# A change to a kernel

A Trainium2 kernel in raw Bass. Each change is traced through the code before it is run; then its result is given, and at the end why.

## The inputs

From the reference program:

~~~python
kernel_name = 'mk_cond_resid_d1_seqx_r4_8c6c49'
_drawn_inputs = setup_inputs
def setup_inputs(seed: int=0):
    np.random.seed(seed)
    _w = jnp.asarray
    def _rec_inputs():
        import jax
        import jax.numpy as jnp
        _rk = jax.random.key(seed)
        x = -0.0002928 + 1 * jax.random.normal(jax.random.fold_in(_rk, 1), (64, 64, 256), jnp.float32)
        _lenS = 64 - jax.random.randint(jax.random.fold_in(_rk, 7), (64,), 0, max(1, 64 // 4) + 1, jnp.int32)
        _lenS2 = 64 - jax.random.randint(jax.random.fold_in(_rk, 8), (64,), 0, max(1, 64 // 4) + 1, jnp.int32)
        cond_256 = -0.106481 + 1.03144 * jax.random.normal(jax.random.fold_in(_rk, 11), (64, 64), jnp.float32)
        return (x, cond_256)
    x, cond_256 = _rec_inputs()
    def _L0_cond_setup():
        import jax, jax.numpy as jnp
        import numpy as np
        TOP_K = 2
        EPS = 1e-06
        B, S, H, G, E, M = (2, 512, 256, 64, 8, 512)
        key = jax.random.key(seed)
        ks = jax.random.split(key, 16)
        s_h = 1.0 / np.sqrt(H)
        s_g = 1.0 / np.sqrt(G)
        s_m = 1.0 / np.sqrt(M)
        return {'x': jax.random.normal(ks[0], (B, S, H), jnp.float32), 'genre_embed': jax.random.normal(ks[1], (B, 1, G), jnp.float32), 'rms_w': jnp.ones((H,), jnp.float32), 'wg_W': jax.random.normal(ks[2], (H, E), jnp.float32) * s_h, 'wg_b': jnp.zeros((E,), jnp.float32), 'gg_W': jax.random.normal(ks[3], (G, E), jnp.float32) * s_g, 'gg_b': jnp.zeros((E,), jnp.float32), 'W1': jax.random.normal(ks[4], (E, H, M), jnp.float32) * s_h, 'b1': jnp.zeros((E, M), jnp.float32), 'W2': jax.random.normal(ks[5], (E, M, M), jnp.float32) * s_m, 'b2': jnp.zeros((E, M), jnp.float32), 'W3': jax.random.normal(ks[6], (E, M, H), jnp.float32) * s_m, 'b3': jnp.zeros((E, H), jnp.float32)}
    _L0_cond_all = _L0_cond_setup()
    _L0_cond_in = {k: v for k, v in _L0_cond_all.items() if k in ('rms_w', 'wg_W', 'wg_b', 'gg_W', 'gg_b', 'W1', 'b1', 'W2', 'b2', 'W3', 'b3')}
    del _L0_cond_all
    return {'x': x, 'cond_256': cond_256, 'L0_cond_rms_w': _L0_cond_in['rms_w'], 'L0_cond_wg_W': _L0_cond_in['wg_W'], 'L0_cond_wg_b': _L0_cond_in['wg_b'], 'L0_cond_gg_W': _L0_cond_in['gg_W'], 'L0_cond_gg_b': _L0_cond_in['gg_b'], 'L0_cond_W1': _L0_cond_in['W1'], 'L0_cond_b1': _L0_cond_in['b1'], 'L0_cond_W2': _L0_cond_in['W2'], 'L0_cond_b2': _L0_cond_in['b2'], 'L0_cond_W3': _L0_cond_in['W3'], 'L0_cond_b3': _L0_cond_in['b3']}
def setup_inputs(seed=0):
    import zlib
    import numpy as np
    out = dict(_drawn_inputs(seed))
    spreads = {'L0_cond_rms_w': (1.0, 0.2),
     'L0_cond_wg_b': (0.0, 0.1),
     'L0_cond_gg_b': (0.0, 0.1),
     'L0_cond_b1': (0.0, 0.32),
     'L0_cond_b2': (0.0, 0.1),
     'L0_cond_b3': (0.0, 0.1)}
    factors = {}
    for name, (base, spread) in spreads.items():
        noise = np.random.default_rng([zlib.crc32(name.encode()), seed]).standard_normal(out[name].shape)
        drawn = base * np.exp(spread * noise) if base else spread * noise
        out[name] = jnp.asarray(drawn.astype(out[name].dtype))
    for name, factor in factors.items():
        out[name] = (out[name] * factor).astype(out[name].dtype)
    return out
~~~

## The kernel

This version passes the check below. Parts that the changes do not touch are left out, as marked.

~~~python
from contextlib import ExitStack
import concourse.bass as bass
from concourse import mybir
ALU = mybir.AluOpType
ACT = mybir.ActivationFunctionType
AX = mybir.AxisListType
RED = bass.bass_isa.ReduceOp
F32 = mybir.dt.float32
F16 = mybir.dt.float16
I32 = mybir.dt.int32
U32 = mybir.dt.uint32
P = 128
E = 8
H = 256
M = 512
N = 4096
J = N // P
G = 64
KH = H // P
KM = M // P
T = 256
SUB = T // P
TILES = (2 * N - E) // T + E
COLS = TILES * SUB
MAXT = N // T
RING = 3
GROUPS = TILES // RING
assert TILES % RING == 0
CHUNK = 2048
CHUNKS = 2 * E
WE = 2 * CHUNK
W1_AT, W3_AT, W2_AT = 0, KH * M, KH * M + KM * H
STAGES = 3
PRM = 12 + H
TOP_LOG = 15
WSCALE = float(2.0 ** 14)
EPS = 1e-6
FAR = 1 << 20
BATCH = 8
HALF = CHUNK // 2
EARLY = 8
FILL = 10
LATE = {i: FILL + i for i in range(CHUNKS - FILL)}
PEELED = 3 * RING
assert EARLY % 2 == 0 and FILL == EARLY + 2 and len(LATE) < PEELED
assert all(2 * e + 1 < FILL or 2 * e + 1 - FILL <= e - 2 for e in range(E))
GUEST = {3: ("hi", 6), 4: ("hi", 5), 5: ("lo", 5), 6: ("lo", 6)}
FIRST_STAGED = STAGES + len(GUEST)
SUMS_AFTER_BATCH = {2: 2, 5: 3}
OUT_AT = (2, 2, 2, 3, 4, 5, 6, 7)
WARM_START = 24
BIAS, MANT = 127, 23
VARIANCES_AT = (1, 2, 3, 4)
XT = 4
Q4 = J // 4
def build_moe(nc, x, small_in, cond_in, weights, b3, out):
    with ExitStack() as ctx:
        def sb(name, shape, dt):
            return ctx.enter_context(nc.sbuf_tensor(name, shape, dt))
        def sem(name):
            return ctx.enter_context(nc.semaphore(name))
        w_hi = sb("w_hi", [P, E * WE], F16)
        w_lo = sb("w_lo", [P, E * WE], F16)
        stage = sb("stage", [P, STAGES, CHUNK], F32)
        prm = sb("prm", [P, E, PRM], F32)
        area = sb("area", [P, J * H], F32)
        ident = sb("ident", [P, P], F32)
        tab_from = sb("tab_from", [P, COLS], I32)
# ... lines 69 to 71 left out
        cfrom = sb("cfrom", [P, RING, SUB], I32)
# ... lines 73 to 87 left out
        ssq = sb("ssq", [P, J], F32)
        var = sb("var", [P, J], F32)[:, :]
        rstd = sb("rstd", [P, J], F32)[:, :]
        wsq = sb("wsq", [P, E, 3], F32)
        fsq = sb("fsq", [P, E, 3], F32)
        ones32 = sb("ones32", [P, P], F32)
        act_bias = sb("act_bias", [P, 2], F32)
        expo = sb("expo", [P, E, 5], I32)
        scale = sb("scale", [P, E, 5], F32)
        inv_scale = sb("inv_scale", [P, E, 5], F32)
        bound = sb("bound", [P, E, 2], F32)
# ... lines 99 to 114 left out
        def take(cols):
            at[0] += cols
            return area[:, at[0] - cols:at[0]]
# ... lines 118 to 124 left out
        x_sb = area[:, :].rearrange("p (j h) -> p j h", j=J)
# ... lines 126 to 144 left out
        hot_r = take(BATCH * T).bitcast(F16).rearrange("p (r n c) -> p r n c", r=2, n=BATCH)
        hot_q = take(3 * BATCH * TILES).bitcast(F16).rearrange("p (r n v c) -> p r n v c", r=2, n=BATCH, v=3)
        assert at[0] <= J * H
        def chunk_scale(q, a):
            which = 2 if q % 2 else a
            return scale[:, q // 2, which:which + 1]
        def unread(first, n):
            return w_lo[:, first:first + n].bitcast(mybir.dt.bfloat16)
        xT = w_hi[:, E * WE - XT * 4 * 2 * P:].bitcast(F32).rearrange("p (r c) -> p r c", r=XT)
        gates_t = w_lo[0:E, 3 * WE:3 * WE + 2 * N].bitcast(F32)
        def staged(q):
            if q in GUEST:
                part, e = GUEST[q]
                return (w_hi if part == "hi" else w_lo)[:, e * WE:(e + 1) * WE].bitcast(F32)
            return stage[:, slot_of(q), :]
        def slot_of(q):
            return q if q < STAGES else (q - FIRST_STAGED) % STAGES
        def turn_of(q):
            return 1 if q < STAGES else 2 + (q - FIRST_STAGED) // STAGES
        def ej(ap):
            return ap.rearrange("p (e j) -> p e j", e=E)
        def je(ap):
            return ap.rearrange("p (e j) -> p j e", e=E)
        def by_half(table):
            return table[:, :].rearrange("p (t u) -> p u t", u=SUB)
# ... lines 170 to 173 left out
        bank = [ctx.enter_context(nc.psum_tensor(f"bank{b}", [P, 512], F32)) for b in range(8)]
        ps_gate, ps_genre = bank[6][:, 0:E * J], bank[7][:, 0:E]
        ps_sums, ps_whole = bank[7][:, 16:19], bank[7][:, 32:48]
# ... lines 177 to 184 left out
        s_w = [sem(f"s_w{c}") for c in range(STAGES)]
        s_out0 = sem("s_out0")
# ... lines 187 to 191 left out
        s_gmm = sem("s_gmm")
        s_gts = sem("s_gts")
        s_gate = sem("s_gate")
        s_ssq = sem("s_ssq")
# ... lines 196 to 198 left out
        s_wsq = sem("s_wsq")
        s_sum = sem("s_sum")
        s_act = sem("s_act")
        s_whole = sem("s_whole")
        s_pool = sem("s_pool")
        s_wsc = sem("s_wsc")
        s_whi = sem("s_whi")
        s_low_p = sem("s_low_p")
        s_low_v = sem("s_low_v")
        s_dve = sem("s_dve")
        s_diff = sem("s_diff")
        s_exp = sem("s_exp")
# ... lines 211 to 218 left out
        s_own = sem("s_own")
        s_idx = sem("s_idx")
        s_prm = sem("s_prm")
# ... lines 222 to 235 left out
        s_y32 = sem("s_y32")
        s_y = sem("s_y")
        s_add = sem("s_add")
        def by_gpsimd(q):
            return q < EARLY
        def lows(q):
            by_pool = 2 * min(q + 1, EARLY)
            return by_pool, 2 * (q + 1) - by_pool
        def wait_staged(engine, q):
            if q in GUEST:
                engine.wait_ge(s_guest[q - STAGES], 16)
            else:
                engine.wait_ge(s_w[slot_of(q)], 16 * turn_of(q))
        def wait_lows(engine, q):
            by_pool, by_dve = lows(q)
            engine.wait_ge(s_low_p, by_pool)
            if by_dve:
                engine.wait_ge(s_low_v, by_dve)
        block = ctx.enter_context(nc.Block())
        @block.sync
        def _(sp):
            for c in range(Q4):
                js = J // Q4
                if c == 1:
                    sp.dma_start(packed[:, :], small_in).then_inc(s_small, 16)
                sp.dma_start(area[:, c * js * H:(c + 1) * js * H],
                             x.rearrange("(p j) h -> p (j h)", p=P)[:, c * js * H:(c + 1) * js * H])\
                  .then_inc(s_x[c], 16)
            for q in range(CHUNKS):
                if q in GUEST:
                    if q == 6:
                        sp.wait_ge(s_ssq, J)
                    sp.dma_start(staged(q), weights[q]).then_inc(s_guest[q - STAGES], 16)
                else:
                    if q >= FIRST_STAGED:
                        wait_lows(sp, q - FIRST_STAGED if q < FIRST_STAGED + STAGES else q - STAGES)
                    sp.dma_start(staged(q), weights[q]).then_inc(s_w[slot_of(q)], 16)
                if q == STAGES - 1:
                    sp.dma_start(prm[:, :, 12:PRM], b3.unsqueeze(0).to_broadcast([P, E, H])).then_inc(s_b3, 16)
                for n, after in enumerate(OUT_AT):
                    if after == q:
                        rows = slice(n * N // len(OUT_AT), (n + 1) * N // len(OUT_AT))
                        sp.dma_start(out[rows, :], x[rows, :]).then_inc(s_out0, 16)
        @block.gpsimd
        def _(pool):
            chain = [0]
            def link(ins):
                chain[0] += 1
                ins.then_inc(s_pool, 1)
                pool.wait_ge(s_pool, chain[0])
# ... lines 286 to 302 left out
            def power_of_two(to, exponent, square):
                link(pool.tensor_scalar(exponent, square.bitcast(I32), -0.5 * 2.0 ** -MANT, 1.5 * BIAS,
                                        ALU.mult, ALU.add))
                return pool.tensor_scalar(to.bitcast(I32), exponent, float(TOP_LOG), 2.0 ** MANT, ALU.add, ALU.mult)
            def inverse(to, exponent):
                return pool.tensor_scalar(to.bitcast(I32), exponent, -2.0 ** MANT,
                                          (2.0 * BIAS - TOP_LOG) * 2.0 ** MANT, ALU.mult, ALU.add)
# ... lines 310 to 315 left out
            def parameters(first, n):
                es = slice(first, first + n)
                one, two = bound[:, es, 0], bound[:, es, 1]
                w1_sq, w2_sq = fsq[:, es, 0], fsq[:, es, 2]
                pool.wait_ge(s_wsc, first + n)
                link(pool.tensor_scalar(one, w1_sq, xmax4, None, ALU.mult))
                link(pool.tensor_tensor(one, one, whole[:, es], ALU.add))
                link(pool.tensor_tensor(two, one, w2_sq, ALU.mult))
                link(pool.tensor_tensor(two, two, whole[:, E + first:E + first + n], ALU.add))
                link(power_of_two(scale[:, es, 3:5], expo[:, es, 3:5], bound[:, es, :]))
                link(inverse(inv_scale[:, es, :], expo[:, es, :]))
                c1, c2, c3 = (prm[:, es, c] for c in range(3))
                s1, s3, s2, sh1, sh2 = (scale[:, es, c] for c in range(5))
                inv_s1, inv_s3, inv_s2, inv_sh1, inv_sh2 = (inv_scale[:, es, c] for c in range(5))
                pool.tensor_scalar(c1, sh1, inv_sx, None, ALU.mult)
                pool.tensor_tensor(c2, sh2, inv_sh1, ALU.mult)
                pool.tensor_tensor(c3, inv_sh2, inv_s3, ALU.mult)
                for at, sh in ((4, sh1), (8, sh2)):
                    bias = prm[:, es, at:at + 4]
                    link(pool.tensor_tensor(bias, bias, sh.unsqueeze(2).to_broadcast([P, n, 4]), ALU.mult))
                pool.tensor_tensor(c1, c1, inv_s1, ALU.mult)
                return pool.tensor_tensor(c2, c2, inv_s2, ALU.mult)
            def low_parts(q):
                for a in range(2):
                    at_w = q * CHUNK + a * HALF
                    pool.wait_ge(s_whi, 2 * q + a + 1)
                    pool.tensor_tensor(w_lo[:, at_w:at_w + HALF], staged(q)[:, a * HALF:(a + 1) * HALF],
                                       w_hi[:, at_w:at_w + HALF], ALU.subtract).then_inc(s_low_p, 1)
            def inverse_rms(c):
                pool.wait_ge(s_var, c + 1)
                js = slice(c * J // 4, (c + 1) * J // 4)
                pool.tensor_tensor(rstd[:, js], var[:, js], halves[:, js], ALU.pow).then_inc(s_pow, 1)
# ... lines 348 to 352 left out
            link(power_of_two(sx, xexpo, xmax_all))
            link(inverse(inv_sx, xexpo))
            pool.memset(prm[:, :, 3:4], 0.0).then_inc(s_sx, 1)
            for q in range(4):
                low_parts(q)
            pool.wait_ge(s_whole, 1)
            parameters(0, 2)
            for q in range(4, EARLY):
                low_parts(q)
            parameters(2, 2)
            def copy_columns(to, table, i, signal):
                pool.tensor_copy(to, table[:, bass.ds(i * SUB, SUB)]).then_inc(signal, 1)
            def gather(i, s, copied):
                pool.wait_ge(s_idx, copied)
                pool.sem_inc(s_own, 1)
                for u in range(SUB):
                    pool.indirect_dma_start(
                        out=xg[:, s, u, :], out_offset=None, in_=x,
                        in_offset=bass.IndirectOffsetOnAxis(ap=cfrom[:, s, u:u + 1].bitcast(U32), axis=0),
                    ).then_inc(s_xg[s], 16)
            def copy_parameters(i, s):
                e = pool.value_load(etile[0:1, bass.ds(i, 1)], min_val=0, max_val=E - 1)
                pool.tensor_copy(cprm[:, s, :], prm[:, :, :].rearrange("p e c -> p (e c)")
                                 [:, bass.ds(e * PRM, PRM)]).then_inc(s_prm, 1)
            def add_rows(i, s):
                for u in range(SUB):
                    pool.indirect_dma_start(
                        out=out, out_offset=bass.IndirectOffsetOnAxis(ap=cto[:, s, u:u + 1].bitcast(U32), axis=0),
                        in_=yb[:, s, u, :], in_offset=None, bounds_check=N - 1, oob_is_err=False,
                        compute_op=ALU.add,
                    ).then_inc(s_add, 16)
            def step(i, s, first=False, late=None, next2=True, next3=True):
                s2 = (s + 2) % RING
                copy_columns(cto[:, s, :], tab_to, i, s_idx)
                if next3:
                    pool.wait_ge(s_xp, i + 1)
                    copy_columns(cfrom[:, s, :], tab_from, i + 3, s_idx)
                    gather(i + 3, s, RING + 2 * i + 2)
                else:
                    last = TILES - RING
                    pool.wait_ge(s_idx, RING + 2 * last + (i - last) + 1)
                if late is not None and late % 2:
                    link(parameters(late // 2, 1))
                if next2:
                    copy_parameters(i + 2, s2)
                pool.wait_ge(s_y, 2 * i + 3)
                pool.sem_inc(s_own, 1)
                if not first:
                    pool.wait_ge(s_add, i * SUB * 16)
                    pool.sem_inc(s_own, 1)
                if next2:
                    copy_columns(cw[:, s2, :], tab_w, i + 2, s_cw)
                add_rows(i, s)
            pool.wait_ge(s_from, 1)
            for i in range(RING):
                copy_columns(cfrom[:, i, :], tab_from, i, s_idx)
                gather(i, i, i + 1)
            pool.wait_ge(s_tab, 1)
            pool.wait_ge(s_b3, 16)
            for i in range(2):
                copy_parameters(i, i)
                copy_columns(cw[:, i, :], tab_w, i, s_cw)
            link(parameters(EARLY // 2, 1))
            pool.wait_ge(s_out0, len(OUT_AT) * 16)
            for i in range(PEELED):
                step(i, i % RING, first=(i == 0), late=LATE.get(i))
            with pool.Fori(PEELED // RING, GROUPS - 1, 1) as g:
                for s in range(RING):
                    step(g * RING + s, s)
# ... lines 422 to 426 left out
        def _(act):
            act.dma_start(cond_g[:, :], cond_in).then_inc(s_small, 16)
            for j in range(J):
                if j % 4 == 0:
                    act.wait_ge(s_x[j // 4], 16)
                act.activation(unread(E * WE - (J - j) * H, H), x_sb[:, j, :], ACT.Square,
                               accum_out=ssq[:, j:j + 1]).then_inc(s_ssq, 1)
            chain = [0]
            def link(ins):
                chain[0] += 1
                ins.then_inc(s_act, 1)
                act.wait_ge(s_act, chain[0])
            def squares(q):
                wait_staged(act, q)
                if q % 2:
                    act.activation(unread(q * CHUNK, CHUNK), staged(q), ACT.Square,
                                   accum_out=wsq[:, q // 2, 2:3]).then_inc(s_wsq, 1)
                else:
                    for a in range(2):
                        act.activation(unread(q * CHUNK + a * HALF, HALF),
                                       staged(q)[:, a * HALF:(a + 1) * HALF], ACT.Square,
                                       accum_out=wsq[:, q // 2, a:a + 1]).then_inc(s_wsq, 1)
            def weight_scales(e):
                act.wait_ge(s_sum, e + 1)
                if e == 0:
                    act.activation(whole, ps_whole, ACT.Copy).then_inc(s_whole, 1)
                act.activation(fsq[:, e, :], ps_sums, ACT.Copy)
                link(act.activation(expo[:, e, 0:3], ps_sums.bitcast(I32), ACT.Identity,
                                    scale=-0.5 * 2.0 ** -MANT, bias=act_bias[:, 0:1]))
                link(act.activation(scale[:, e, 0:3].bitcast(I32), expo[:, e, 0:3], ACT.Identity,
                                    scale=2.0 ** MANT, bias=act_bias[:, 1:2]))
                act.sem_inc(s_wsc, 1)
            def high_parts(q):
                for a in range(2):
                    half = staged(q)[:, a * HALF:(a + 1) * HALF]
                    ins = act.activation(w_hi[:, q * CHUNK + a * HALF:q * CHUNK + (a + 1) * HALF], half, ACT.Copy,
                                         scale=chunk_scale(q, a))
                    if by_gpsimd(q):
                        ins = act.activation(half, half, ACT.Copy, scale=chunk_scale(q, a))
                    ins.then_inc(s_whi, 1)
            act.wait_ge(s_const, 8)
            for q in range(4):
                squares(q)
            for e in range(EARLY // 2):
                weight_scales(e)
                high_parts(2 * e)
                high_parts(2 * e + 1)
                if e == 0:
                    act.wait_ge(s_diff, 1)
                    act.activation(ex, cand_ex, ACT.Exp).then_inc(s_exp, 1)
                if 2 * e + 4 < FILL:
                    squares(2 * e + 4)
                    squares(2 * e + 5)
            weight_scales(EARLY // 2)
            def x_high(i):
                act.wait_ge(s_xp, i + 1)
                act.activation(xt_hi, ps_x[:, :], ACT.Copy, scale=sx).then_inc(s_xhi, 1)
            def activate(i, slot, layer):
                if layer == 0:
                    act.wait_ge(s_prm, i + 1)
                done, signal, to = ((s_l1, s_h1f, h1_32), (s_l2, s_h2f, h2_32))[layer]
                for b in range(2):
                    act.wait_ge(done, 2 * i + b + 1)
                    for a in range(2):
                        m = 2 * b + a
                        act.activation(to[:, m * T:(m + 1) * T], ps_h[layer][b][:, a * T:(a + 1) * T], ACT.Relu,
                                       bias=cprm[:, slot, 4 + 4 * layer + m:5 + 4 * layer + m],
                                       scale=cprm[:, slot, layer:layer + 1]).then_inc(signal, 1)
            def weigh(i, slot):
                act.wait_ge(s_y32, i + 2)
                act.wait_ge(s_cw, i + 1)
                for u in range(SUB):
                    act.activation(yb[:, slot, u, :], y32[:, u * H:(u + 1) * H], ACT.Copy,
                                   scale=cw[:, slot, u:u + 1]).then_inc(s_y, 1)
            def step(i, s, late=None, next1=True, next2=True):
                activate(i, s, 1)
                if next1:
                    activate(i + 1, (s + 1) % RING, 0)
                if next2:
                    x_high(i + 2)
                if late is not None:
                    late_chunk(late)
                weigh(i, s)
            def late_chunk(q):
                if q % 2 == 0:
                    weight_scales(q // 2)
                high_parts(q)
                if q + 2 < CHUNKS:
                    squares(q + 2)
            act.wait_ge(s_tab, 1)
            act.wait_ge(s_sx, 1)
            act.sem_inc(s_y, 1)
            x_high(0)
            high_parts(EARLY)
            squares(EARLY + 2)
            activate(0, 0, 0)
            x_high(1)
            high_parts(EARLY + 1)
            squares(EARLY + 3)
            for i in range(PEELED):
                step(i, i % RING, late=LATE.get(i))
            with act.Fori(PEELED // RING, GROUPS - 1, 1) as g:
                for s in range(RING):
                    step(g * RING + s, s)
# ... lines 531 to 534 left out
        def _(dve):
            chain = [0]
            def link(ins):
                chain[0] += 1
                ins.then_inc(s_dve, 1)
                dve.wait_ge(s_dve, chain[0])
            def low_parts(q):
                for a in range(2):
                    at_w = q * CHUNK + a * HALF
                    dve.wait_ge(s_whi, 2 * q + a + 1)
                    dve.scalar_tensor_tensor(
                        w_lo[:, at_w:at_w + HALF], staged(q)[:, a * HALF:(a + 1) * HALF],
                        chunk_scale(q, a), w_hi[:, at_w:at_w + HALF], ALU.mult, ALU.subtract)\
                        .then_inc(s_low_v, 1)
            dve.memset(ones8, 1.0)
            link(dve.memset(restart[:, :], 1.0))
            link(dve.memset(ej(restart[:, :])[:, :, 0:1], 0.0))
# ... lines 552 to 576 left out
                link(dve.tensor_tensor(rstd, rstd, rms_tmp, ALU.mult))
            def gates_out(jq):
                dve.wait_ge(s_gmm, 2 * jq + 2)
                dve.tensor_copy(gates_t[:, jq * 4 * P:(jq + 1) * 4 * P], bank[4 + jq % 2][0:E, :]).then_inc(s_gts, 1)
            for jq in range(Q4):
                for k in range(KH):
                    u = KH * jq + k
# ... lines 584 to 672 left out
            link(dve.tensor_copy(wsum, inv[:, :, 2, :]))
            link(dve.tensor_tensor(wsum, wsum, inv[:, :, 1, :], ALU.add))
            dve.tensor_scalar(by_half(tab_w), wsum, 1.0 / WSCALE, None, ALU.mult).then_inc(s_tab, 1)
            def x_low(i):
                dve.wait_ge(s_xhi, i + 1)
                dve.scalar_tensor_tensor(xt_lo, ps_x[:, :], sx, xt_hi, ALU.mult, ALU.subtract).then_inc(s_xs, 1)
            def split(i, layer):
                full, half_done, signal = ((s_h1f, s_h1h, s_h1), (s_h2f, s_h2h, s_h2))[layer]
                h, hi, lo = ((h1_32, h1_hi, h1_lo), (h2_32, h2_hi, h2_lo))[layer]
                for b in range(2):
                    cols = slice(b * 2 * T, (b + 1) * 2 * T)
                    dve.wait_ge(full, 4 * i + 2 * b + 2)
                    dve.tensor_copy(hi[:, cols], h[:, cols]).then_inc(half_done, 1)
                    dve.wait_ge(half_done, 2 * i + b + 1)
                    dve.tensor_tensor(lo[:, cols], h[:, cols], hi[:, cols], ALU.subtract).then_inc(signal, 1)
            def finish(i, slot):
                dve.wait_ge(s_l3, i + 1)
                dve.wait_ge(s_y, 2 * i + 1)
                dve.scalar_tensor_tensor(
                    y32.rearrange("p (u h) -> p u h", u=SUB), ps_y[:, :].rearrange("p (u h) -> p u h", u=SUB),
                    cprm[:, slot, 2:3], cprm[:, slot, 12:PRM].unsqueeze(1).to_broadcast([P, SUB, H]),
                    ALU.mult, ALU.add).then_inc(s_y32, 1)
            def step(i, s, late=None, next1=True, next2=True):
                split(i, 1)
                if next1:
                    split(i + 1, 0)
                if next2:
                    x_low(i + 2)
                if late is not None:
                    low_parts(late)
                finish(i, s)
            dve.wait_ge(s_sx, 1)
            dve.sem_inc(s_y32, 1)
            x_low(0)
            low_parts(EARLY)
            split(0, 0)
            x_low(1)
            low_parts(EARLY + 1)
            for i in range(PEELED):
                step(i, i % RING, late=LATE.get(i))
            with dve.Fori(PEELED // RING, GROUPS - 1, 1) as g:
                for s in range(RING):
                    step(g * RING + s, s)
# ... lines 716 to 719 left out
        def _(pe):
            def keep_busy(n, operand):
                for _ in range(n):
                    nc.tensor.matmul(bank[7][:, 0:operand.shape[-1]], operand[:, 0:P], operand, start=True, stop=True)
# ... lines 724 to 733 left out
            def gates(jq):
                if jq >= 2:
                    pe.wait_ge(s_gts, jq - 1)
                for k in range(KH):
                    u = KH * jq + k
                    pe.wait_ge(s_xts, u + 1)
                    nc.tensor.matmul(bank[4 + jq % 2][0:E, :], wgs[:, k, :], xT[:, u % XT, :],
                                     start=(k == 0), stop=(k == KH - 1)).then_inc(s_gmm, 1)
            def gates_back(jq):
                pe.wait_ge(s_gts, jq + 1)
                for j in range(4 * jq, 4 * jq + 4):
                    ins = nc.tensor.transpose(ps_gate[:, j * E:(j + 1) * E], gates_t[:, j * P:(j + 1) * P],
                                              ident[0:E, 0:E])
                return ins
            def weight_sums(e):
                pe.wait_ge(s_wsq, 3 * (e + 1))
                if e == 0:
                    pe.wait_ge(s_norm, 1)
                    nc.tensor.matmul(ps_whole, ones32[:, :], part, start=True, stop=True)
                else:
                    pe.wait_ge(s_wsc, e)
                nc.tensor.matmul(ps_sums, ones32[:, :], wsq[:, e, :], start=True, stop=True).then_inc(s_sum, 1)
            pe.wait_ge(s_const, 1)
            keep_busy(WARM_START, ones16[:, :])
            pe.wait_ge(s_cid, 1)
            transposes(0)
            pe.wait_ge(s_wgs, 1)
            nc.tensor.matmul(ps_genre, cond_s, ggw_s, start=True, stop=True).then_inc(s_genre, 1)
            for jq in range(1, Q4):
                transposes(jq)
                gates(jq - 1)
                if jq >= 2:
                    gates_back(jq - 2)
            weight_sums(0)
            gates(Q4 - 1)
            gates_back(Q4 - 2)
            gates_back(Q4 - 1).then_inc(s_gate, 1)
            pe.wait_ge(s_const, 8)
            pe.wait_ge(s_sel, 1)
            nc.tensor.matmul(ps_behind, behind[:, :], sel16, start=True, stop=True)
            nc.tensor.matmul(ps_total, ones16[:, :], sel16, start=True, stop=True).then_inc(s_cnt, 1)
            weight_sums(1)
            for b in range(2 * J // BATCH):
                pe.wait_ge(s_hot, b + 1)
                for n in range(BATCH):
# ... lines 779 to 786 left out
            def transpose_x(i, slot, turn):
                pe.wait_ge(s_xg[slot], turn * SUB * 16)
                if not (isinstance(i, int) and i == 0):
                    pe.wait_ge(s_xs, i)
                for k in range(KH):
                    for u in range(SUB):
                        ins = nc.tensor.transpose(ps_x[:, k * T + u * P:k * T + (u + 1) * P],
                                                  xg[:, slot, u, k * P:(k + 1) * P], ident[:, :])
                ins.then_inc(s_xp, 1)
            def weights_at(i):
                return pe.value_load(etile[0:1, bass.ds(i, 1)], min_val=0, max_val=E - 1) * WE
# ... lines 798 to 809 left out
            def layer1(i, w):
                if isinstance(i, int):
                    wait_lows(pe, 2 * min(i, E - 1) + 1)
                pe.wait_ge(s_xs, i + 1)
                layer(w, W1_AT, KH, (xt_hi, xt_lo), ps_h[0], s_l1)
            def layer2(i, w):
                pe.wait_ge(s_h1, 2 * i + 2)
                layer(w, W2_AT, KM, (h1_hi, h1_lo), ps_h[1], s_l2)
# ... lines 818 to 826 left out
                                wp[:, bass.ds(w + (W3_AT + k * H), H)],
                                start=(k == 0 and n == 0), stop=(k == KM - 1 and n == 2))
                ins.then_inc(s_l3, 1)
            def step(i, s, turn, next1=True, next2=True):
                w = weights_at(i)
                layer2(i, w)
                if next1:
                    layer1(i + 1, weights_at(i + 1))
                if next2:
                    transpose_x(i + 2, (s + 2) % RING, turn + (s + 2) // RING + 1)
                layer3(i, w)
            weight_sums(4)
            pe.wait_ge(s_tab, 1)
            transpose_x(0, 0, 1)
            layer1(0, weights_at(0))
            transpose_x(1, 1, 1)
            for i in range(PEELED):
                if i in (0, 2, 4):
                    weight_sums(5 + i // 2)
                step(i, i % RING, i // RING)
            wait_lows(pe, CHUNKS - 1)
            with pe.Fori(PEELED // RING, GROUPS - 1, 1) as g:
                for s in range(RING):
# ... lines 850 to 853 left out
def kernel(x, cond_256, L0_cond_rms_w, L0_cond_wg_W, L0_cond_wg_b, L0_cond_gg_W, L0_cond_gg_b,
# ... lines 855 to 880 left out
    args = [nc.dram_tensor(f"in_{name}", a.shape, F32, kind="ExternalInput").ap() for name, a in arrays.items()]
    out = nc.dram_tensor("out", (N, H), F32, kind="ExternalOutput").ap()
# ... lines 883 to 886 left out
~~~

## The check

Each version is built for the chip and then run in the instruction-level simulator with its race detector on. The run must end, and the outputs must be finite and agree with the reference within bounds. A version can fail by a data race, a semaphore race, a deadlock, NaN or inf, wrong values, a read of memory that it has not written, or a refusal by the build. The simulator fills memory that was never written with NaN and refuses most reads of bytes that still belong to an earlier tile.

## Change 1, to the kernel above

~~~diff
--- before.py
+++ after.py
@@ -38,16 +38,23 @@
 FAR = 1 << 20
 BATCH = 8
 HALF = CHUNK // 2
-EARLY = 8
-FILL = 10
-LATE = {i: FILL + i for i in range(CHUNKS - FILL)}
 PEELED = 3 * RING
-assert EARLY % 2 == 0 and FILL == EARLY + 2 and len(LATE) < PEELED
-assert all(2 * e + 1 < FILL or 2 * e + 1 - FILL <= e - 2 for e in range(E))
-GUEST = {3: ("hi", 6), 4: ("hi", 5), 5: ("lo", 5), 6: ("lo", 6)}
-FIRST_STAGED = STAGES + len(GUEST)
-SUMS_AFTER_BATCH = {2: 2, 5: 3}
-OUT_AT = (2, 2, 2, 3, 4, 5, 6, 7)
+EARLY = 5
+SQUARED = 12
+GUEST = {3: ("lo", 2), 4: ("lo", 3), 5: ("lo", 4), 6: ("lo", 5), 7: ("hi", 5), 8: ("lo", 6), 9: ("hi", 6),
+         10: ("lo", 7), 11: ("hi", 7)}
+RINGED = {0: (0, 1, None), 1: (1, 1, None), 2: (2, 1, None), 12: (0, 2, 0), 13: (1, 2, 1), 14: (2, 2, 2),
+          15: (0, 3, 12)}
+BEHIND = {5: 7, 6: 9, 7: 11}
+LOWS_AT = {0: (4, 5), 1: (6, 7), 2: (8, 9), 3: (10, 11, 12), 4: (13,), 5: (14, 15)}
+SQUARES_AT = {0: (12, 13), 1: (14,), 4: (15,)}
+HIGHS_AT = {2: 5, 3: 6, 5: 7}
+SUMS_AT = {2: 6, 5: 7}
+PARAMETERS_AT = {4: 6, 5: 7}
+assert max(LOWS_AT) < PEELED and sorted(GUEST | RINGED) == list(range(CHUNKS))
+assert all(2 * e + 1 in sum((LOWS_AT[i] for i in LOWS_AT if i <= e - 2), ()) for e in range(2, E))
+SUMS_AFTER_BATCH = {3: 4, 7: 5}
+OUT_PARTS = 8
 WARM_START = 24
 BIAS, MANT = 127, 23
 VARIANCES_AT = (1, 2, 3, 4)
@@ -88,10 +95,11 @@
         ssq = sb("ssq", [P, J], F32)
         var = sb("var", [P, J], F32)[:, :]
         rstd = sb("rstd", [P, J], F32)[:, :]
-        wsq = sb("wsq", [P, E, 3], F32)
+        wsq = sb("wsq", [P, E, 4], F32)
         fsq = sb("fsq", [P, E, 3], F32)
         ones32 = sb("ones32", [P, P], F32)
         act_bias = sb("act_bias", [P, 2], F32)
+        unread_late = sb("unread_late", [P, HALF], mybir.dt.bfloat16)
         expo = sb("expo", [P, E, 5], I32)
         scale = sb("scale", [P, E, 5], F32)
         inv_scale = sb("inv_scale", [P, E, 5], F32)
@@ -145,22 +153,18 @@
         hot_r = take(BATCH * T).bitcast(F16).rearrange("p (r n c) -> p r n c", r=2, n=BATCH)
         hot_q = take(3 * BATCH * TILES).bitcast(F16).rearrange("p (r n v c) -> p r n v c", r=2, n=BATCH, v=3)
         assert at[0] <= J * H
+        def unread(first, n):
+            return w_hi[:, first:first + n].bitcast(mybir.dt.bfloat16)
         def chunk_scale(q, a):
             which = 2 if q % 2 else a
             return scale[:, q // 2, which:which + 1]
-        def unread(first, n):
-            return w_lo[:, first:first + n].bitcast(mybir.dt.bfloat16)
         xT = w_hi[:, E * WE - XT * 4 * 2 * P:].bitcast(F32).rearrange("p (r c) -> p r c", r=XT)
-        gates_t = w_lo[0:E, 3 * WE:3 * WE + 2 * N].bitcast(F32)
+        gates_t = w_lo[0:E, 0:WE].bitcast(F32).rearrange("p (r c) -> p r c", r=4)
         def staged(q):
             if q in GUEST:
                 part, e = GUEST[q]
                 return (w_hi if part == "hi" else w_lo)[:, e * WE:(e + 1) * WE].bitcast(F32)
-            return stage[:, slot_of(q), :]
-        def slot_of(q):
-            return q if q < STAGES else (q - FIRST_STAGED) % STAGES
-        def turn_of(q):
-            return 1 if q < STAGES else 2 + (q - FIRST_STAGED) // STAGES
+            return stage[:, RINGED[q][0], :]
         def ej(ap):
             return ap.rearrange("p (e j) -> p e j", e=E)
         def je(ap):
@@ -203,8 +207,7 @@
         s_pool = sem("s_pool")
         s_wsc = sem("s_wsc")
         s_whi = sem("s_whi")
-        s_low_p = sem("s_low_p")
-        s_low_v = sem("s_low_v")
+        s_low = sem("s_low")
         s_dve = sem("s_dve")
         s_diff = sem("s_diff")
         s_exp = sem("s_exp")
@@ -236,21 +239,13 @@
         s_y32 = sem("s_y32")
         s_y = sem("s_y")
         s_add = sem("s_add")
-        def by_gpsimd(q):
-            return q < EARLY
-        def lows(q):
-            by_pool = 2 * min(q + 1, EARLY)
-            return by_pool, 2 * (q + 1) - by_pool
+        def wait_lows(engine, q):
+            engine.wait_ge(s_low, 2 * (q + 1))
         def wait_staged(engine, q):
             if q in GUEST:
                 engine.wait_ge(s_guest[q - STAGES], 16)
             else:
-                engine.wait_ge(s_w[slot_of(q)], 16 * turn_of(q))
-        def wait_lows(engine, q):
-            by_pool, by_dve = lows(q)
-            engine.wait_ge(s_low_p, by_pool)
-            if by_dve:
-                engine.wait_ge(s_low_v, by_dve)
+                engine.wait_ge(s_w[RINGED[q][0]], 16 * RINGED[q][1])
         block = ctx.enter_context(nc.Block())
         @block.sync
         def _(sp):
@@ -263,18 +258,17 @@
                   .then_inc(s_x[c], 16)
             for q in range(CHUNKS):
                 if q in GUEST:
-                    if q == 6:
-                        sp.wait_ge(s_ssq, J)
+                    if q == 11:
+                        sp.wait_ge(s_gmm, KH * Q4)
                     sp.dma_start(staged(q), weights[q]).then_inc(s_guest[q - STAGES], 16)
                 else:
-                    if q >= FIRST_STAGED:
-                        wait_lows(sp, q - FIRST_STAGED if q < FIRST_STAGED + STAGES else q - STAGES)
-                    sp.dma_start(staged(q), weights[q]).then_inc(s_w[slot_of(q)], 16)
-                if q == STAGES - 1:
+                    if RINGED[q][2] is not None:
+                        wait_lows(sp, RINGED[q][2])
+                    sp.dma_start(staged(q), weights[q]).then_inc(s_w[RINGED[q][0]], 16)
+                if q == SQUARED - 1:
                     sp.dma_start(prm[:, :, 12:PRM], b3.unsqueeze(0).to_broadcast([P, E, H])).then_inc(s_b3, 16)
-                for n, after in enumerate(OUT_AT):
-                    if after == q:
-                        rows = slice(n * N // len(OUT_AT), (n + 1) * N // len(OUT_AT))
+                    for n in range(OUT_PARTS):
+                        rows = slice(n * N // OUT_PARTS, (n + 1) * N // OUT_PARTS)
                         sp.dma_start(out[rows, :], x[rows, :]).then_inc(s_out0, 16)
         @block.gpsimd
         def _(pool):
@@ -335,12 +329,6 @@
                     link(pool.tensor_tensor(bias, bias, sh.unsqueeze(2).to_broadcast([P, n, 4]), ALU.mult))
                 pool.tensor_tensor(c1, c1, inv_s1, ALU.mult)
                 return pool.tensor_tensor(c2, c2, inv_s2, ALU.mult)
-            def low_parts(q):
-                for a in range(2):
-                    at_w = q * CHUNK + a * HALF
-                    pool.wait_ge(s_whi, 2 * q + a + 1)
-                    pool.tensor_tensor(w_lo[:, at_w:at_w + HALF], staged(q)[:, a * HALF:(a + 1) * HALF],
-                                       w_hi[:, at_w:at_w + HALF], ALU.subtract).then_inc(s_low_p, 1)
             def inverse_rms(c):
                 pool.wait_ge(s_var, c + 1)
                 js = slice(c * J // 4, (c + 1) * J // 4)
@@ -353,22 +341,15 @@
             link(power_of_two(sx, xexpo, xmax_all))
             link(inverse(inv_sx, xexpo))
             pool.memset(prm[:, :, 3:4], 0.0).then_inc(s_sx, 1)
-            for q in range(4):
-                low_parts(q)
             pool.wait_ge(s_whole, 1)
-            parameters(0, 2)
-            for q in range(4, EARLY):
-                low_parts(q)
-            parameters(2, 2)
+            link(parameters(0, EARLY + 1))
             def copy_columns(to, table, i, signal):
                 pool.tensor_copy(to, table[:, bass.ds(i * SUB, SUB)]).then_inc(signal, 1)
-            def gather(i, s, copied):
-                pool.wait_ge(s_idx, copied)
-                pool.sem_inc(s_own, 1)
+            def gather(s, rows):
                 for u in range(SUB):
                     pool.indirect_dma_start(
                         out=xg[:, s, u, :], out_offset=None, in_=x,
-                        in_offset=bass.IndirectOffsetOnAxis(ap=cfrom[:, s, u:u + 1].bitcast(U32), axis=0),
+                        in_offset=bass.IndirectOffsetOnAxis(ap=rows[:, u:u + 1].bitcast(U32), axis=0),
                     ).then_inc(s_xg[s], 16)
             def copy_parameters(i, s):
                 e = pool.value_load(etile[0:1, bass.ds(i, 1)], min_val=0, max_val=E - 1)
@@ -387,12 +368,14 @@
                 if next3:
                     pool.wait_ge(s_xp, i + 1)
                     copy_columns(cfrom[:, s, :], tab_from, i + 3, s_idx)
-                    gather(i + 3, s, RING + 2 * i + 2)
+                    pool.wait_ge(s_idx, 2 * i + 2)
+                    pool.sem_inc(s_own, 1)
+                    gather(s, cfrom[:, s, :])
                 else:
                     last = TILES - RING
-                    pool.wait_ge(s_idx, RING + 2 * last + (i - last) + 1)
-                if late is not None and late % 2:
-                    link(parameters(late // 2, 1))
+                    pool.wait_ge(s_idx, 2 * last + (i - last) + 1)
+                if late is not None:
+                    link(parameters(late, 1))
                 if next2:
                     copy_parameters(i + 2, s2)
                 pool.wait_ge(s_y, 2 * i + 3)
@@ -405,17 +388,15 @@
                 add_rows(i, s)
             pool.wait_ge(s_from, 1)
             for i in range(RING):
-                copy_columns(cfrom[:, i, :], tab_from, i, s_idx)
-                gather(i, i, i + 1)
+                gather(i, tab_from[:, i * SUB:(i + 1) * SUB])
             pool.wait_ge(s_tab, 1)
             pool.wait_ge(s_b3, 16)
             for i in range(2):
                 copy_parameters(i, i)
                 copy_columns(cw[:, i, :], tab_w, i, s_cw)
-            link(parameters(EARLY // 2, 1))
-            pool.wait_ge(s_out0, len(OUT_AT) * 16)
+            pool.wait_ge(s_out0, OUT_PARTS * 16)
             for i in range(PEELED):
-                step(i, i % RING, first=(i == 0), late=LATE.get(i))
+                step(i, i % RING, first=(i == 0), late=PARAMETERS_AT.get(i))
             with pool.Fori(PEELED // RING, GROUPS - 1, 1) as g:
                 for s in range(RING):
                     step(g * RING + s, s)
@@ -429,7 +410,7 @@
             for j in range(J):
                 if j % 4 == 0:
                     act.wait_ge(s_x[j // 4], 16)
-                act.activation(unread(E * WE - (J - j) * H, H), x_sb[:, j, :], ACT.Square,
+                act.activation(unread(j * H, H), x_sb[:, j, :], ACT.Square,
                                accum_out=ssq[:, j:j + 1]).then_inc(s_ssq, 1)
             chain = [0]
             def link(ins):
@@ -438,14 +419,18 @@
                 act.wait_ge(s_act, chain[0])
             def squares(q):
                 wait_staged(act, q)
-                if q % 2:
-                    act.activation(unread(q * CHUNK, CHUNK), staged(q), ACT.Square,
-                                   accum_out=wsq[:, q // 2, 2:3]).then_inc(s_wsq, 1)
-                else:
-                    for a in range(2):
-                        act.activation(unread(q * CHUNK + a * HALF, HALF),
-                                       staged(q)[:, a * HALF:(a + 1) * HALF], ACT.Square,
-                                       accum_out=wsq[:, q // 2, a:a + 1]).then_inc(s_wsq, 1)
+                for a in range(2):
+                    n = 2 * q + a
+                    if q < 2 * EARLY:
+                        junk = unread(n * HALF, HALF)
+                    elif q < SQUARED:
+                        act.wait_ge(s_wsq, n - 3)
+                        junk = unread((n - 4) * HALF, HALF)
+                    else:
+                        act.wait_ge(s_wsq, n)
+                        junk = unread_late[:, :]
+                    act.activation(junk, staged(q)[:, a * HALF:(a + 1) * HALF], ACT.Square,
+                                   accum_out=wsq[:, q // 2, 2 * (q % 2) + a:2 * (q % 2) + a + 1]).then_inc(s_wsq, 1)
             def weight_scales(e):
                 act.wait_ge(s_sum, e + 1)
                 if e == 0:
@@ -461,23 +446,24 @@
                     half = staged(q)[:, a * HALF:(a + 1) * HALF]
                     ins = act.activation(w_hi[:, q * CHUNK + a * HALF:q * CHUNK + (a + 1) * HALF], half, ACT.Copy,
                                          scale=chunk_scale(q, a))
-                    if by_gpsimd(q):
-                        ins = act.activation(half, half, ACT.Copy, scale=chunk_scale(q, a))
                     ins.then_inc(s_whi, 1)
             act.wait_ge(s_const, 8)
+            act.wait_ge(s_ssq, J)
             for q in range(4):
                 squares(q)
-            for e in range(EARLY // 2):
+            for e in range(EARLY):
                 weight_scales(e)
+                if e == EARLY - 1:
+                    act.wait_ge(s_wsq, 2 * SQUARED)
                 high_parts(2 * e)
                 high_parts(2 * e + 1)
-                if e == 0:
+                if e == 1:
                     act.wait_ge(s_diff, 1)
                     act.activation(ex, cand_ex, ACT.Exp).then_inc(s_exp, 1)
-                if 2 * e + 4 < FILL:
+                if 2 * e + 4 < SQUARED:
                     squares(2 * e + 4)
                     squares(2 * e + 5)
-            weight_scales(EARLY // 2)
+            weight_scales(EARLY)
             def x_high(i):
                 act.wait_ge(s_xp, i + 1)
                 act.activation(xt_hi, ps_x[:, :], ACT.Copy, scale=sx).then_inc(s_xhi, 1)
@@ -498,33 +484,29 @@
                 for u in range(SUB):
                     act.activation(yb[:, slot, u, :], y32[:, u * H:(u + 1) * H], ACT.Copy,
                                    scale=cw[:, slot, u:u + 1]).then_inc(s_y, 1)
-            def step(i, s, late=None, next1=True, next2=True):
+            def step(i, s, squared=(), late=None, next1=True, next2=True):
                 activate(i, s, 1)
                 if next1:
                     activate(i + 1, (s + 1) % RING, 0)
                 if next2:
                     x_high(i + 2)
+                for q in squared:
+                    squares(q)
                 if late is not None:
-                    late_chunk(late)
+                    if late > EARLY:
+                        weight_scales(late)
+                    wait_lows(act, BEHIND[late])
+                    high_parts(2 * late)
+                    high_parts(2 * late + 1)
                 weigh(i, s)
-            def late_chunk(q):
-                if q % 2 == 0:
-                    weight_scales(q // 2)
-                high_parts(q)
-                if q + 2 < CHUNKS:
-                    squares(q + 2)
             act.wait_ge(s_tab, 1)
             act.wait_ge(s_sx, 1)
             act.sem_inc(s_y, 1)
             x_high(0)
-            high_parts(EARLY)
-            squares(EARLY + 2)
             activate(0, 0, 0)
             x_high(1)
-            high_parts(EARLY + 1)
-            squares(EARLY + 3)
             for i in range(PEELED):
-                step(i, i % RING, late=LATE.get(i))
+                step(i, i % RING, squared=SQUARES_AT.get(i, ()), late=HIGHS_AT.get(i))
             with act.Fori(PEELED // RING, GROUPS - 1, 1) as g:
                 for s in range(RING):
                     step(g * RING + s, s)
@@ -545,7 +527,7 @@
                     dve.scalar_tensor_tensor(
                         w_lo[:, at_w:at_w + HALF], staged(q)[:, a * HALF:(a + 1) * HALF],
                         chunk_scale(q, a), w_hi[:, at_w:at_w + HALF], ALU.mult, ALU.subtract)\
-                        .then_inc(s_low_v, 1)
+                        .then_inc(s_low, 1)
             dve.memset(ones8, 1.0)
             link(dve.memset(restart[:, :], 1.0))
             link(dve.memset(ej(restart[:, :])[:, :, 0:1], 0.0))
@@ -577,7 +559,7 @@
                 link(dve.tensor_tensor(rstd, rstd, rms_tmp, ALU.mult))
             def gates_out(jq):
                 dve.wait_ge(s_gmm, 2 * jq + 2)
-                dve.tensor_copy(gates_t[:, jq * 4 * P:(jq + 1) * 4 * P], bank[4 + jq % 2][0:E, :]).then_inc(s_gts, 1)
+                dve.tensor_copy(gates_t[:, jq % 4, :], bank[4 + jq % 2][0:E, :]).then_inc(s_gts, 1)
             for jq in range(Q4):
                 for k in range(KH):
                     u = KH * jq + k
@@ -673,6 +655,8 @@
             link(dve.tensor_copy(wsum, inv[:, :, 2, :]))
             link(dve.tensor_tensor(wsum, wsum, inv[:, :, 1, :], ALU.add))
             dve.tensor_scalar(by_half(tab_w), wsum, 1.0 / WSCALE, None, ALU.mult).then_inc(s_tab, 1)
+            for q in range(2):
+                low_parts(q)
             def x_low(i):
                 dve.wait_ge(s_xhi, i + 1)
                 dve.scalar_tensor_tensor(xt_lo, ps_x[:, :], sx, xt_hi, ALU.mult, ALU.subtract).then_inc(s_xs, 1)
@@ -692,24 +676,24 @@
                     y32.rearrange("p (u h) -> p u h", u=SUB), ps_y[:, :].rearrange("p (u h) -> p u h", u=SUB),
                     cprm[:, slot, 2:3], cprm[:, slot, 12:PRM].unsqueeze(1).to_broadcast([P, SUB, H]),
                     ALU.mult, ALU.add).then_inc(s_y32, 1)
-            def step(i, s, late=None, next1=True, next2=True):
+            def step(i, s, late=(), next1=True, next2=True):
                 split(i, 1)
                 if next1:
                     split(i + 1, 0)
                 if next2:
                     x_low(i + 2)
-                if late is not None:
-                    low_parts(late)
+                for q in late:
+                    low_parts(q)
                 finish(i, s)
             dve.wait_ge(s_sx, 1)
             dve.sem_inc(s_y32, 1)
             x_low(0)
-            low_parts(EARLY)
+            low_parts(2)
             split(0, 0)
             x_low(1)
-            low_parts(EARLY + 1)
+            low_parts(3)
             for i in range(PEELED):
-                step(i, i % RING, late=LATE.get(i))
+                step(i, i % RING, late=LOWS_AT.get(i, ()))
             with dve.Fori(PEELED // RING, GROUPS - 1, 1) as g:
                 for s in range(RING):
                     step(g * RING + s, s)
@@ -742,17 +726,19 @@
             def gates_back(jq):
                 pe.wait_ge(s_gts, jq + 1)
                 for j in range(4 * jq, 4 * jq + 4):
-                    ins = nc.tensor.transpose(ps_gate[:, j * E:(j + 1) * E], gates_t[:, j * P:(j + 1) * P],
+                    ins = nc.tensor.transpose(ps_gate[:, j * E:(j + 1) * E], gates_t[:, jq % 4, j % 4 * P:(j % 4 + 1) * P],
                                               ident[0:E, 0:E])
                 return ins
             def weight_sums(e):
-                pe.wait_ge(s_wsq, 3 * (e + 1))
+                pe.wait_ge(s_wsq, 4 * (e + 1))
                 if e == 0:
                     pe.wait_ge(s_norm, 1)
                     nc.tensor.matmul(ps_whole, ones32[:, :], part, start=True, stop=True)
                 else:
                     pe.wait_ge(s_wsc, e)
-                nc.tensor.matmul(ps_sums, ones32[:, :], wsq[:, e, :], start=True, stop=True).then_inc(s_sum, 1)
+                nc.tensor.matmul(ps_sums, ones32[:, :], wsq[:, e, 0:3], start=True, stop=False)
+                nc.tensor.matmul(ps_sums[:, 2:3], ones32[:, :], wsq[:, e, 3:4], start=False, stop=True)\
+                  .then_inc(s_sum, 1)
             pe.wait_ge(s_const, 1)
             keep_busy(WARM_START, ones16[:, :])
             pe.wait_ge(s_cid, 1)
@@ -760,19 +746,22 @@
             pe.wait_ge(s_wgs, 1)
             nc.tensor.matmul(ps_genre, cond_s, ggw_s, start=True, stop=True).then_inc(s_genre, 1)
             for jq in range(1, Q4):
+                if jq == Q4 - 1:
+                    weight_sums(0)
                 transposes(jq)
                 gates(jq - 1)
                 if jq >= 2:
                     gates_back(jq - 2)
-            weight_sums(0)
             gates(Q4 - 1)
             gates_back(Q4 - 2)
             gates_back(Q4 - 1).then_inc(s_gate, 1)
+            weight_sums(1)
+            weight_sums(2)
             pe.wait_ge(s_const, 8)
             pe.wait_ge(s_sel, 1)
             nc.tensor.matmul(ps_behind, behind[:, :], sel16, start=True, stop=True)
             nc.tensor.matmul(ps_total, ones16[:, :], sel16, start=True, stop=True).then_inc(s_cnt, 1)
-            weight_sums(1)
+            weight_sums(3)
             for b in range(2 * J // BATCH):
                 pe.wait_ge(s_hot, b + 1)
                 for n in range(BATCH):
@@ -827,23 +816,22 @@
                                 wp[:, bass.ds(w + (W3_AT + k * H), H)],
                                 start=(k == 0 and n == 0), stop=(k == KM - 1 and n == 2))
                 ins.then_inc(s_l3, 1)
-            def step(i, s, turn, next1=True, next2=True):
+            def step(i, s, turn, sums=None, next1=True, next2=True):
                 w = weights_at(i)
                 layer2(i, w)
+                if sums is not None:
+                    weight_sums(sums)
                 if next1:
                     layer1(i + 1, weights_at(i + 1))
                 if next2:
                     transpose_x(i + 2, (s + 2) % RING, turn + (s + 2) // RING + 1)
                 layer3(i, w)
-            weight_sums(4)
             pe.wait_ge(s_tab, 1)
             transpose_x(0, 0, 1)
             layer1(0, weights_at(0))
             transpose_x(1, 1, 1)
             for i in range(PEELED):
-                if i in (0, 2, 4):
-                    weight_sums(5 + i // 2)
-                step(i, i % RING, i // RING)
+                step(i, i % RING, i // RING, sums=SUMS_AT.get(i))
             wait_lows(pe, CHUNKS - 1)
             with pe.Fori(PEELED // RING, GROUPS - 1, 1) as g:
                 for s in range(RING):
~~~

### Trace

1. The hunks in order.
- Constants: `EARLY = 5`, `SQUARED = 12`, nine guests, `RINGED`, `BEHIND` and the per-step schedules.
- SBUF: `wsq` is 4 wide; `unread_late` is new (2 KiB per partition).
- `unread` moves to `w_hi`; `gates_t` becomes 4 slots in lo region 0; `staged` uses `RINGED`.
- Semaphores: `s_low` replaces `s_low_p`/`s_low_v`.
- SP: chunk 11 waits on `s_gmm`, ring reloads wait per `RINGED`; b3 and `out` copies follow chunk 11.
- Pool: no low parts, one `parameters(0, EARLY + 1)`, first gathers read `tab_from`, `s_idx` counts change.
- ACT: halved squares, no in-place scaling, highs at steps 2, 3, 5.
- DVE: all low parts.
- PE: `weight_sums` moves and gains a second matmul.

2. Region map. `WE` = 4096 and `w_hi` has 32768 columns. `xT` takes the last 4*4*2*128 = 4096 columns, which is hi 7. Guests take lo 2 to 7 and hi 5, 6, 7. Square junk: x uses `unread(j * H, H)`, columns 0 to 8191 (hi 0, 1); chunks 0 to 9 use columns 0 to 20479 (hi 0 to 4). `gates_t` is lo 0. No guest meets junk or gates. Only chunk 11 shares with `xT`, and `sp.wait_ge(s_gmm, KH * Q4)` = 16 is the last gate matmul, after every `xT` read.

3. Can junk writes collide? `act.wait_ge(s_ssq, J)` separates x junk from chunk junk. For n = 20 the wait is `s_wsq` >= 17 and junk goes to columns 16384 onward, last written by n = 16, whose completion makes 17. For n = 23 the wait is 20, matching n = 19. Late n = 24 waits 24 before writing `unread_late`. `high_parts(2e)` over junk in region e comes after `s_sum` e+1, hence `s_wsq` 4(e+1); region 4, used again by chunks 10 and 11, is covered by `act.wait_ge(s_wsq, 2 * SQUARED)`.

4. Are guests destroyed before their last read?
- Lo guests: chunk 3 in lo 2 is overwritten by low 4, chunk 4 in lo 3 by low 6, chunk 5 in lo 4 by low 8, chunk 6 in lo 5 by low 10, chunk 8 in lo 6 by low 12, chunk 10 in lo 7 by low 14. DVE is a strict FIFO and runs lows in ascending order, between the low that reads a guest and the low that overwrites it `split` makes DVE wait on its own later `half_done` increments, and each low waits `s_whi` for its own chunk, so ACT has read it too.
- Hi guests: chunk 7 in hi 5 is overwritten by high 10, chunk 9 in hi 6 by high 12, chunk 11 in hi 7 by high 14. `wait_lows(act, BEHIND[late])` gives 7, 9, 11, exactly those.

5. Ring: 12 reuses slot 0 after low 0, 13 slot 1 after low 1, 14 slot 2 after low 2, 15 slot 0 after low 12. Waits on `s_w` are 16, 32, 48 for slot 0. Low q follows high q, and ACT squares q before high q in order, so every reader is done.

6. Gates ring of 4, `Q4` = 8. `gates_out(4)` rewrites slot 0 after `s_gmm` >= 10. PE issues `gates_back(0)` in loop trip 2 and `gates(4)` in trip 5. The Trainium skill's TensorE page says matmuls complete in program order, so the slot has been read. For jq = 7, `gates_back(3)` is in trip 5 and `gates(7)` follows the loop. Low 0 rewrites lo 0 only after the tables are built from the gates.

7. Does early work deadlock? `weight_sums(0)` at trip 7 needs `s_wsq` 4, from chunks 0 and 1, whose DMAs have no wait. It also needs `s_norm`, whose producer is left out, and ACT needs `s_const` 8, also left out; neither can be traced. `gates_back(Q4 - 1)` raises `s_gate` before sums 1 and 2. ACT at e = 0 squares 4 and 5, giving 12 for sums 2. At e = 1 it waits `s_diff`, fed from the gates. Sums 3 need 16, from chunks 6 and 7 after the exp; sums 4 need 20 (e = 2), sums 5 need 24 (e = 3), and chunk 11 needs only `s_gmm`. Batches number 8, so keys 3 and 7 both occur. Pool's `parameters(0, 6)` waits `s_wsc` 6, from `weight_scales(5)`; the printed gathers come after it and feed none of these.

8. Peeled steps.
- Step 0: ACT squares 12, 13 (`s_wsq` 28); DVE lows 4, 5.
- Step 1: squares 14; lows 6, 7; PE `layer1(2)` needs low 5, present.
- Step 2: PE sums 6 needs 28 and `s_wsc` 6; ACT highs 10, 11 after low 7; DVE lows 8, 9, from early highs.
- Step 3: ACT scales 6 needs `s_sum` 7, highs 12, 13 after low 9; DVE lows 10, 11, 12.
- Step 4: squares 15 needs low 12 through SP, done; low 13 has high 13; pool `parameters(6, 1)` has `s_wsc` 7.
- Step 5: PE sums 7 needs 32, present, and raises `s_sum` 8; ACT highs 14, 15 after low 11; DVE lows 14, 15; pool `parameters(7, 1)`.
- Step 6: `layer1(7)` needs low 15, from step 5.
No cycle appears. Parameters for expert 6 are ready before tile 6 is copied, and expert 7 before tile 7.

9. `s_idx` counts: the three initial copies are gone, so step i ends its two copies at 2i + 2, as waited. With `TILES` = 39 and last = 36, the first tail wait is 73, which is 72 + 1. The first gathers read `tab_from` after `s_from` >= 1. `cfrom` is first written at step 0, then its gather waits.

10. PSUM. `ps_sums` is written with start=True over 3 columns, then column 2 with start=False. The PSUM page says bits set by the first make the second add, giving both halves of W2. Columns 0 and 1 get no stop=True of their own, but that page says `last_mm` has no observable effect on hardware. The `s_wsc` wait keeps the next start behind ACT's reads. Is bank 7 disturbed by `transposes(7)` or by a late `ps_genre` read? Those lines are left out; the printed gates use banks 4, 5 and 6.

11. Values. Removing `half * scale` in place pairs with DVE's `scalar_tensor_tensor(... chunk_scale ... mult, subtract)`, which scales raw data itself. Every low part now uses that form, so none sees unscaled minus scaled. The scalar is a [P, 1] fp32 SBUF operand, legal for VectorE.

12. Space grows by 2 KiB plus 128 bytes; the total cannot be formed from the printed lines. The lengths of `s_guest` and the tail calls to `step` are unseen.

13. The riskiest new access is `high_parts(14)` writing hi 7 over staged chunk 11; `wait_lows(act, BEHIND[late])` closes it, with the `s_gmm` wait guarding its load over `xT`. What remains is the unseen `s_norm` producer and bank 7 around the earlier `weight_sums(0)`. No printed line yields a fault, so a pass is expected.

Verdict before the run: it passes the check (chance of passing: 77 in 100).

### Result

The version passed the check. It also gave the right result on a Trainium2 chip.

## Why change 1 passed

A near version failed with a data race:

~~~text
RaceCondition: Single-core race (core 0)
READ(prm) without proper synchronization with prior op WRITE(prm) which is Pool instruction #45, but this READ is only synchronized with Pool instructions through #44.
Prior Instruction I-160 :  PL TensorTensor wait:S[s_pool]>=19 out=[dt.float32@prm_set:[[2144, 128], [268, 6]]] in=[dt.float32@prm_set:[[2144, 128], [268, 6]], dt.float32@inv_scale_set:[[40, 128], [5, 6]]] op=AluOpType.mult 
Current Instruction I-192 :  PL TensorCopy out=[dt.float32@cprm_set:[[804, 128], [1, 268]]] in=[dt.float32@prm_set:R[Pool_tmp_197][[2144, 128], [1, 268]]]  update:S[s_prm]++1
~~~

From that version to this one:

~~~diff
--- before.py
+++ after.py
@@ -343,5 +343,5 @@
             pool.memset(prm[:, :, 3:4], 0.0).then_inc(s_sx, 1)
             pool.wait_ge(s_whole, 1)
-            parameters(0, EARLY + 1)
+            link(parameters(0, EARLY + 1))
             def copy_columns(to, table, i, signal):
                 pool.tensor_copy(to, table[:, bass.ds(i * SUB, SUB)]).then_inc(signal, 1)
~~~

The near version breaks at Pool's first `copy_parameters`, which reads `prm`. `parameters()` ends with two multiplies, on `c1` and `c2`, and returns only the last without an increment. In the earlier kernel the unlinked `parameters(2, 2)` was followed by `copy_columns(cfrom...)` and `pool.wait_ge(s_idx, copied)`. That wait on a later Pool instruction came before `copy_parameters` read `prm`. The change makes the gathers read `tab_from` directly, so those copies and waits go.

The near version had bare `parameters(0, EARLY + 1)`. Its message names Pool #45, a `TensorTensor` multiply over 6 experts writing `prm`, against the `TensorCopy` into `cprm` that updates `s_prm`, synchronised only through #44. The printed `wait:S[s_pool]>=19` suggests that I-160 is the `c1` multiply, the first after the last inner link; this is likely, since the message shows no offset.

`link(parameters(0, EARLY + 1))` puts an increment on the `c2` multiply and waits for it, which also covers the `c1` multiply before it on each core. The rule comes from the message and agrees with the Trainium skill's GPSIMD page: program order on Pool is not completion, and a wait on the producer's semaphore is needed where another core wrote. Here both instructions start at partition 0, so each core reads only partitions that it wrote itself; no chip run of the near version is shown.

The trace in hindsight. The forecast was right, but not through the decisive line: step 9 notes "the three initial copies are gone" and never asks what their `s_idx` waits had ordered, and step 7 treats `parameters(0, 6)` only for `s_wsc`. The added `link` is never discussed.
Step 12 is false: "2 KiB plus 128 bytes". `wsq` grows from 3 to 4 columns over 8 experts in fp32, so by 32 bytes.
Steps 7, 10 and 13 rested on left-out lines for `s_norm`, `s_const` and bank 7, and step 12 for `s_guest` and the tail calls; the pass settles these for this build and run. The region map, the ring, `s_wsq` and `BEHIND` recount correctly.

To carry over. When a change removes Pool copies together with their semaphore waits, check which earlier unlinked Pool writes those waits had also covered before a later Pool read, and find the `link` that replaces them.
